# Re-spacing the feed-forward generator beside the attention loop, and a deeper, two-tile ring in the final projection with its last addition moved to GpSimd

A Trainium2 kernel in raw Bass, reviewed for correctness before it was run.

## The reference

~~~python
import numpy as np
import jax
import jax.numpy as jnp
def _softmax(x, axis=-1):
    return jax.nn.softmax(x, axis=axis)
def _gelu(x):
    return jax.nn.gelu(x, approximate=True)
def _silu(x):
    return jax.nn.silu(x)
def _sigmoid(x):
    return jax.nn.sigmoid(x)
def _layernorm(x, axis=-1, eps=1e-05):
    m = jnp.mean(x, axis=axis, keepdims=True)
    v = jnp.var(x, axis=axis, keepdims=True)
    return (x - m) / jnp.sqrt(v + eps)
def _scatter_add(tgt, idx, src, axis=0):
    return tgt.at[idx].add(src)
def _segment_sum(src, seg, n):
    return jax.ops.segment_sum(src, seg, n)
kernel_name = 'mk_prb_d1_jaxref_r4_7dc0e7'
def setup_inputs(seed: int=0):
    np.random.seed(seed)
    _w = jnp.asarray
    def _L0_attn_setup():
        import jax, jax.numpy as jnp
        import numpy as np
        EPS = 1e-05
        NUM_HEADS = 16
        def _yat_dense(x, w, b, alpha):
            dot = x @ w
            dist = jnp.sum(x * x, axis=-1, keepdims=True) + jnp.sum(w * w, axis=0) - 2.0 * dot
            y = dot * dot / (dist + EPS) + b
            dout = w.shape[1]
            scale = (jnp.sqrt(jnp.float32(dout)) / jnp.log(jnp.float32(1 + dout))) ** alpha
            return y * scale
        key = jax.random.key(seed)
        ks = jax.random.split(key, 5)
        B, S, D = (4, 256, 256)
        sc = jnp.float32(1.0 / np.sqrt(D))
        f32 = jnp.float32
        return {'inputs_q': jax.random.normal(ks[0], (B, S, D), f32), 'wq': jax.random.normal(ks[1], (D, D), f32) * sc, 'bq': jnp.zeros((D,), f32), 'aq': jnp.ones((1,), f32), 'wk': jax.random.normal(ks[2], (D, D), f32) * sc, 'bk': jnp.zeros((D,), f32), 'ak': jnp.ones((1,), f32), 'wv': jax.random.normal(ks[3], (D, D), f32) * sc, 'bv': jnp.zeros((D,), f32), 'av': jnp.ones((1,), f32), 'wo': jax.random.normal(ks[4], (D, D), f32) * sc, 'bo': jnp.zeros((D,), f32)}
    _L0_attn_in = _L0_attn_setup()
    def _L0_ffn_setup():
        import jax, jax.numpy as jnp
        import numpy as np
        DIM = 256
        DEPTH = 2
        HEADS = 8
        DIM_HEAD = 64
        WINDOW = 128
        INNER = HEADS * DIM_HEAD
        HID = int(DIM * 4 * 2 / 3)
        B, N = (2, 2048)
        QK_SCALE = 8.0
        def shift_token(t):
            t1, t2 = jnp.split(t, 2, axis=-1)
            t2 = jnp.pad(t2, ((0, 0), (1, 0), (0, 0)))[:, :-1]
            return jnp.concatenate([t1, t2], axis=-1)
        def l2norm(t):
            return t / jnp.clip(jnp.linalg.norm(t, axis=-1, keepdims=True), 1e-12)
        def rotate_half(x):
            x1, x2 = jnp.split(x, 2, axis=-1)
            return jnp.concatenate([-x2, x1], axis=-1)
        def rotary_xpos(q, k):
            n = q.shape[-2]
            half_idx = jnp.arange(0, DIM_HEAD, 2, dtype=jnp.float32)
            inv_freq = 1.0 / 10000.0 ** (half_idx / DIM_HEAD)
            t = jnp.arange(n, dtype=jnp.float32)
            freqs = t[:, None] * inv_freq[None, :]
            freqs = jnp.concatenate([freqs, freqs], axis=-1)
            base = (half_idx + 0.4 * DIM_HEAD) / (1.4 * DIM_HEAD)
            power = (t - n // 2) / float(WINDOW // 2)
            scale = base[None, :] ** power[:, None]
            scale = jnp.concatenate([scale, scale], axis=-1)
            cos, sin = (jnp.cos(freqs), jnp.sin(freqs))
            q = q * cos * scale + rotate_half(q) * sin * scale
            k = k * cos / scale + rotate_half(k) * sin / scale
            return (q, k)
        def local_attention(q, k, v):
            b, h, n, d = q.shape
            w = n // WINDOW
            bq = q.reshape(b, h, w, WINDOW, d) * QK_SCALE
            bk = k.reshape(b, h, w, WINDOW, d)
            bv = v.reshape(b, h, w, WINDOW, d)
            def look_around(t):
                p = jnp.pad(t, ((0, 0), (0, 0), (1, 0), (0, 0), (0, 0)))
                return jnp.concatenate([p[:, :, :w], p[:, :, 1:]], axis=3)
            bk, bv = (look_around(bk), look_around(bv))
            bt = jnp.arange(n).reshape(w, WINDOW)
            btp = jnp.pad(bt, ((1, 0), (0, 0)), constant_values=-1)
            btk = jnp.concatenate([btp[:w], btp[1:]], axis=1)
            sim = jnp.einsum('bhwid,bhwjd->bhwij', bq, bk)
            i = bt[:, :, None]
            j = btk[:, None, :]
            mask = (i < j) | (i > j + WINDOW) | (j == -1)
            sim = jnp.where(mask, -jnp.finfo(sim.dtype).max, sim)
            attn = jax.nn.softmax(sim, axis=-1)
            out = jnp.einsum('bhwij,bhwjd->bhwid', attn, bv)
            return out.reshape(b, h, n, d)
        def _layer(x, wqkv, qs, ksc, wo, lg, lb, w1, b1, w2, b2):
            b, n, _ = x.shape
            h = shift_token(x)
            qkv = h @ wqkv
            q, k, v = jnp.split(qkv, 3, axis=-1)
            to_heads = lambda t: t.reshape(b, n, HEADS, DIM_HEAD).transpose(0, 2, 1, 3)
            q, k, v = (to_heads(q), to_heads(k), to_heads(v))
            q = l2norm(q) * qs
            k = l2norm(k) * ksc
            q, k = rotary_xpos(q, k)
            o = local_attention(q, k, v)
            o = o.transpose(0, 2, 1, 3).reshape(b, n, INNER)
            x = x + o @ wo
            h = shift_token(x)
            mu = h.mean(-1, keepdims=True)
            var = h.var(-1, keepdims=True)
            h = (h - mu) / jnp.sqrt(var + 1e-05) * lg + lb
            h = h @ w1 + b1
            a, g = jnp.split(h, 2, axis=-1)
            h = a * jax.nn.gelu(g, approximate=False)
            x = x + h @ w2 + b2
            return x
        key = jax.random.key(seed)
        ks = jax.random.split(key, 6)
        return {'x': jax.random.normal(ks[0], (B, N, DIM), jnp.float32), 'wqkv': jax.random.normal(ks[1], (DEPTH, DIM, 3 * INNER), jnp.float32) * 0.02, 'q_scale': jnp.ones((DEPTH, DIM_HEAD), jnp.float32), 'k_scale': jnp.ones((DEPTH, DIM_HEAD), jnp.float32), 'wo': jax.random.normal(ks[2], (DEPTH, INNER, DIM), jnp.float32) * 0.02, 'ln_g': jnp.ones((DEPTH, DIM), jnp.float32), 'ln_b': jnp.zeros((DEPTH, DIM), jnp.float32), 'w1': jax.random.normal(ks[3], (DEPTH, DIM, 2 * HID), jnp.float32) * 0.02, 'b1': jnp.zeros((DEPTH, 2 * HID), jnp.float32), 'w2': jax.random.normal(ks[4], (DEPTH, HID, DIM), jnp.float32) * 0.02, 'b2': jnp.zeros((DEPTH, DIM), jnp.float32)}
    _L0_ffn_in = _L0_ffn_setup()
    _d = {'L0_attn_inputs_q': _L0_attn_in['inputs_q'], 'L0_attn_wq': _L0_attn_in['wq'], 'L0_attn_bq': _L0_attn_in['bq'], 'L0_attn_aq': _L0_attn_in['aq'], 'L0_attn_wk': _L0_attn_in['wk'], 'L0_attn_bk': _L0_attn_in['bk'], 'L0_attn_ak': _L0_attn_in['ak'], 'L0_attn_wv': _L0_attn_in['wv'], 'L0_attn_bv': _L0_attn_in['bv'], 'L0_attn_av': _L0_attn_in['av'], 'L0_attn_wo': _L0_attn_in['wo'], 'L0_attn_bo': _L0_attn_in['bo'], 'L0_ffn_wqkv': _L0_ffn_in['wqkv'], 'L0_ffn_q_scale': _L0_ffn_in['q_scale'], 'L0_ffn_k_scale': _L0_ffn_in['k_scale'], 'L0_ffn_wo': _L0_ffn_in['wo'], 'L0_ffn_ln_g': _L0_ffn_in['ln_g'], 'L0_ffn_ln_b': _L0_ffn_in['ln_b'], 'L0_ffn_w1': _L0_ffn_in['w1'], 'L0_ffn_b1': _L0_ffn_in['b1'], 'L0_ffn_w2': _L0_ffn_in['w2'], 'L0_ffn_b2': _L0_ffn_in['b2']}
    _x0 = _d['L0_attn_inputs_q']
    _d['L0_attn_inputs_q'] = jax.random.normal(jax.random.fold_in(jax.random.key(seed), 1), (1, 4096, 256), dtype=_x0.dtype)
    del _x0
    return _d
def reference(L0_attn_inputs_q, L0_attn_wq, L0_attn_bq, L0_attn_aq, L0_attn_wk, L0_attn_bk, L0_attn_ak, L0_attn_wv, L0_attn_bv, L0_attn_av, L0_attn_wo, L0_attn_bo, L0_ffn_wqkv, L0_ffn_q_scale, L0_ffn_k_scale, L0_ffn_wo, L0_ffn_ln_g, L0_ffn_ln_b, L0_ffn_w1, L0_ffn_b1, L0_ffn_w2, L0_ffn_b2):
    def _L0_attn_ref(inputs_q, wq, bq, aq, wk, bk, ak, wv, bv, av, wo, bo):
        import jax, jax.numpy as jnp
        import numpy as np
        EPS = 1e-05
        NUM_HEADS = 16
        def _yat_dense(x, w, b, alpha):
            dot = x @ w
            dist = jnp.sum(x * x, axis=-1, keepdims=True) + jnp.sum(w * w, axis=0) - 2.0 * dot
            y = dot * dot / (dist + EPS) + b
            dout = w.shape[1]
            scale = (jnp.sqrt(jnp.float32(dout)) / jnp.log(jnp.float32(1 + dout))) ** alpha
            return y * scale
        B, S, D = inputs_q.shape
        H = NUM_HEADS
        Dh = D // H
        q = _yat_dense(inputs_q, wq, bq, aq).reshape(B, S, H, Dh)
        k = _yat_dense(inputs_q, wk, bk, ak).reshape(B, S, H, Dh)
        v = _yat_dense(inputs_q, wv, bv, av).reshape(B, S, H, Dh)
        attn = jnp.einsum('bqhd,bkhd->bhqk', q, k)
        sq = attn * attn
        qn = jnp.sum(q * q, axis=-1)
        kn = jnp.sum(k * k, axis=-1)
        nsum = (qn + kn).transpose(0, 2, 1)[..., None]
        w = sq / (nsum - 2.0 * sq + EPS)
        w = jax.nn.softmax(w, axis=-1)
        out = jnp.einsum('bhqk,bkhd->bqhd', w, v).reshape(B, S, D)
        return out @ wo + bo
    def _L0_ffn_ref(x, wqkv, q_scale, k_scale, wo, ln_g, ln_b, w1, b1, w2, b2):
        import jax, jax.numpy as jnp
        import numpy as np
        DIM = 256
        DEPTH = 2
        HEADS = 8
        DIM_HEAD = 64
        WINDOW = 128
        INNER = HEADS * DIM_HEAD
        HID = int(DIM * 4 * 2 / 3)
        B, N = (2, 2048)
        QK_SCALE = 8.0
        def shift_token(t):
            t1, t2 = jnp.split(t, 2, axis=-1)
            t2 = jnp.pad(t2, ((0, 0), (1, 0), (0, 0)))[:, :-1]
            return jnp.concatenate([t1, t2], axis=-1)
        def l2norm(t):
            return t / jnp.clip(jnp.linalg.norm(t, axis=-1, keepdims=True), 1e-12)
        def rotate_half(x):
            x1, x2 = jnp.split(x, 2, axis=-1)
            return jnp.concatenate([-x2, x1], axis=-1)
        def rotary_xpos(q, k):
            n = q.shape[-2]
            half_idx = jnp.arange(0, DIM_HEAD, 2, dtype=jnp.float32)
            inv_freq = 1.0 / 10000.0 ** (half_idx / DIM_HEAD)
            t = jnp.arange(n, dtype=jnp.float32)
            freqs = t[:, None] * inv_freq[None, :]
            freqs = jnp.concatenate([freqs, freqs], axis=-1)
            base = (half_idx + 0.4 * DIM_HEAD) / (1.4 * DIM_HEAD)
            power = (t - n // 2) / float(WINDOW // 2)
            scale = base[None, :] ** power[:, None]
            scale = jnp.concatenate([scale, scale], axis=-1)
            cos, sin = (jnp.cos(freqs), jnp.sin(freqs))
            q = q * cos * scale + rotate_half(q) * sin * scale
            k = k * cos / scale + rotate_half(k) * sin / scale
            return (q, k)
        def local_attention(q, k, v):
            b, h, n, d = q.shape
            w = n // WINDOW
            bq = q.reshape(b, h, w, WINDOW, d) * QK_SCALE
            bk = k.reshape(b, h, w, WINDOW, d)
            bv = v.reshape(b, h, w, WINDOW, d)
            def look_around(t):
                p = jnp.pad(t, ((0, 0), (0, 0), (1, 0), (0, 0), (0, 0)))
                return jnp.concatenate([p[:, :, :w], p[:, :, 1:]], axis=3)
            bk, bv = (look_around(bk), look_around(bv))
            bt = jnp.arange(n).reshape(w, WINDOW)
            btp = jnp.pad(bt, ((1, 0), (0, 0)), constant_values=-1)
            btk = jnp.concatenate([btp[:w], btp[1:]], axis=1)
            sim = jnp.einsum('bhwid,bhwjd->bhwij', bq, bk)
            i = bt[:, :, None]
            j = btk[:, None, :]
            mask = (i < j) | (i > j + WINDOW) | (j == -1)
            sim = jnp.where(mask, -jnp.finfo(sim.dtype).max, sim)
            attn = jax.nn.softmax(sim, axis=-1)
            out = jnp.einsum('bhwij,bhwjd->bhwid', attn, bv)
            return out.reshape(b, h, n, d)
        def _layer(x, wqkv, qs, ksc, wo, lg, lb, w1, b1, w2, b2):
            b, n, _ = x.shape
            h = shift_token(x)
            qkv = h @ wqkv
            q, k, v = jnp.split(qkv, 3, axis=-1)
            to_heads = lambda t: t.reshape(b, n, HEADS, DIM_HEAD).transpose(0, 2, 1, 3)
            q, k, v = (to_heads(q), to_heads(k), to_heads(v))
            q = l2norm(q) * qs
            k = l2norm(k) * ksc
            q, k = rotary_xpos(q, k)
            o = local_attention(q, k, v)
            o = o.transpose(0, 2, 1, 3).reshape(b, n, INNER)
            x = x + o @ wo
            h = shift_token(x)
            mu = h.mean(-1, keepdims=True)
            var = h.var(-1, keepdims=True)
            h = (h - mu) / jnp.sqrt(var + 1e-05) * lg + lb
            h = h @ w1 + b1
            a, g = jnp.split(h, 2, axis=-1)
            h = a * jax.nn.gelu(g, approximate=False)
            x = x + h @ w2 + b2
            return x
        for l in range(DEPTH):
            x = _layer(x, wqkv[l], q_scale[l], k_scale[l], wo[l], ln_g[l], ln_b[l], w1[l], b1[l], w2[l], b2[l])
        return x
    x = L0_attn_inputs_q
    xn = _layernorm(x, axis=-1)
    x = x + _L0_attn_ref(xn, L0_attn_wq, L0_attn_bq, L0_attn_aq, L0_attn_wk, L0_attn_bk, L0_attn_ak, L0_attn_wv, L0_attn_bv, L0_attn_av, L0_attn_wo, L0_attn_bo) + _L0_ffn_ref(xn, L0_ffn_wqkv, L0_ffn_q_scale, L0_ffn_k_scale, L0_ffn_wo, L0_ffn_ln_g, L0_ffn_ln_b, L0_ffn_w1, L0_ffn_b1, L0_ffn_w2, L0_ffn_b2)
    return x
_drawn_inputs = setup_inputs
def setup_inputs(seed=0):
    import zlib
    import numpy as np
    out = dict(_drawn_inputs(seed))
    spreads = {'L0_attn_bq': (0.0, 0.8),
     'L0_attn_bk': (0.0, 0.8),
     'L0_attn_bv': (0.0, 0.1),
     'L0_attn_bo': (0.0, 0.1),
     'L0_ffn_q_scale': (1.0, 0.6),
     'L0_ffn_k_scale': (1.0, 0.6),
     'L0_ffn_ln_g': (1.0, 0.6),
     'L0_ffn_ln_b': (0.0, 0.8),
     'L0_ffn_b1': (0.0, 0.8),
     'L0_ffn_b2': (0.0, 0.1)}
    factors = {'L0_attn_wq': 8.0,
     'L0_attn_wk': 8.0,
     'L0_attn_wv': 8.0,
     'L0_ffn_wqkv': 3.765,
     'L0_ffn_wo': 3.683}
    for name, (base, spread) in spreads.items():
        noise = np.random.default_rng([zlib.crc32(name.encode()), seed]).standard_normal(out[name].shape)
        drawn = base * np.exp(spread * noise) if base else spread * noise
        out[name] = jnp.asarray(drawn.astype(out[name].dtype))
    for name, factor in factors.items():
        out[name] = (out[name] * factor).astype(out[name].dtype)
    return out
~~~

## The kernel before

This version passed the check below.

Parts that the change does not touch are left out, as marked.

~~~python
from contextlib import ExitStack
import numpy as np
import concourse.bass as bass
from concourse import mybir
F32 = mybir.dt.float32
BF16 = mybir.dt.bfloat16
I32 = mybir.dt.int32
ALU = mybir.AluOpType
ACT = mybir.ActivationFunctionType
AX = mybir.AxisListType
P = 128
S, D = 4096, 256
T = S // P
DC = D // P
H, DH = 16, D // 16
VW = 32
EPS = 1e-5
G = 512
NG = S // G
Q_PARTS = (0, 0, 1, 1, 0, 2, 1, 2)
K_PARTS = (0, 1, 0, 1, 2, 0, 2, 1)
NB = len(Q_PARTS)
HALF = S // 2
LAST = -3.0e38
class Engine:
    def __init__(self, nc, ctx, eng, name):
        self.e, self.name, self.n, self.seen = eng, name, 0, {}
        self.sem = ctx.enter_context(nc.semaphore("done_" + name))
# ... lines 29 to 40 left out
class Loads:
    def __init__(self, nc, ctx, name):
        self.name, self.n = name, 0
        self.sem = ctx.enter_context(nc.semaphore("dma_" + name))
# ... lines 45 to 111 left out
def project(M, const, keep, dram):
    nc, pe, act, dve, pool, sp = M.nc, M.pe, M.act, M.dve, M.pool, M.sp
    ident, ones = const["ident"], const["ones"]
    with ExitStack() as ctx:
        def sb(name, shape, dt=F32):
            return ctx.enter_context(nc.sbuf_tensor(name, shape, dt))
# ... lines 118 to 142 left out
        ps = [ctx.enter_context(nc.psum_tensor(f"p1_ps{i}", [P, G], F32)) for i in range(8)]
        xload = []
        x_dram = dram["x"].rearrange("(t p) d -> p t d", p=P)
        for g in range(NG):
# ... lines 147 to 149 left out
            xload[g].n = 16
        wl = M.sems("weights")
        for i, n in enumerate("qkv"):
            wl.did(sp.e.dma_start(w[n][:, :, :], dram["w" + n].rearrange("(c p) n -> p c n", p=P)))
            wl.did(sp.e.dma_start(alpha[:, i:i + 1], dram["a" + n].partition_broadcast(P)))
        for n in "qk":
            for c in range(DC):
                wl.did(sp.e.dma_start(bcol[n][:, c:c + 1],
                                      dram["b" + n][c * P:(c + 1) * P].rearrange("(p a) -> p a", a=1)))
        weights = wl.did(sp.e.dma_start(brow[:, :], dram["bv"].partition_broadcast(P)))
        cleared = pool.did(pool.e.memset(sel[:, :], 1.0))
        pool.after(cleared)
# ... lines 162 to 176 left out
        dve.after(agg)
        ve = dve.did(dve.e.tensor_scalar(mv[:, :, 1], mv[:, :, 1], EPS, None, ALU.add))
        *_, rs = rsqrt(pool, rstd[:, :], mv[:, :, 1], tmp[:, :], ve)
        yat = power_of_constant(M, sb, scale[:, :], alpha[:, :],
                                float(np.log(np.sqrt(np.float32(D)) / np.log(np.float32(1 + D)))), weights)
        dve.after(rs)
        normed, evac, normsq = [], [], []
# ... lines 184 to 187 left out
        for g in range(NG):
            sp.after(normed[4 * g + 3])
            xn_store.did(sp.e.dma_start(dram["xn"].rearrange("(t p) d -> p t d", p=P)[:, 4 * g:4 * g + 4, :],
                                        x[:, 4 * g:4 * g + 4, :]))
        act.after(weights)
        for n in "qkv":
            sqd = act.did(act.e.activation(wsq[n][:, :, :], w[n][:, :, :], ACT.Square))
        pe.after(sqd, const["ready"])
        for i, n in enumerate("qk"):
            for c in range(DC):
# ... lines 198 to 203 left out
        dve.after(sums)
        dve.e.tensor_scalar(wcol[:, :], ps[2][:, 0:64:16], EPS, None, ALU.add)
        wsum = dve.did(dve.e.tensor_scalar(wrow[:, :], ps[3][:, 0:D], EPS, None, ALU.add))
        dve.after(yat)
        bvs = dve.did(dve.e.tensor_scalar(brow[:, :], brow[:, :], scale[:, 2:3], None, ALU.mult))
# ... lines 209 to 213 left out
        xn_norms = xn
        pe.after(const["ready"])
        for g in range(NG):
            for c in range(DC):
                i = (g * DC + c) % 2
                pe.after(evac[g * DC + c - 2] if g * DC + c >= 2 else None)
                for j in range(4):
                    pe.after(normed[4 * g + j])
                    tr = pe.e.transpose(ps[i][:, j * P:(j + 1) * P],
                                        x[:, 4 * g + j, c * P:(c + 1) * P], ident[:, :])
                act.after(pe.did(tr))
                evac.append(act.did(act.e.activation(xT[:, c, g * G:(g + 1) * G], ps[i][:, :], ACT.Copy)))
        zeros = pool.did(pool.e.memset(vaug[:, :, :, DH + 1:VW], 0.0))
        ones_col = pool.did(pool.e.memset(vaug[:, :, :, DH:DH + 1], 1.0))
        vh = []
        def value_dots(t):
# ... lines 230 to 232 left out
            vh.append(cur)
            pe.after(old.get("y"), old.get("sq"), evac[-1], weights)
            for kc in range(DC):
                mm = pe.e.matmul(ps[b][:, 0:D], xT[:, kc, t * P:(t + 1) * P], w["v"][:, kc, :],
# ... lines 237 to 241 left out
        for t in range(T):
# ... lines 243 to 246 left out
            cur["y"] = dve.did(dve.e.scalar_tensor_tensor(out=den[:, b, 0:D], in0=ps[b][:, 0:D], scalar=-2.0,
                                                          in1=wrow[:, :], op0=ALU.mult, op1=ALU.add))
            dve.after(cur["y"])
            dv = dve.did(dve.e.tensor_scalar(den[:, b, 0:D], den[:, b, 0:D], xsq[:, t:t + 1], None, ALU.add))
            dve.after(dv)
            rc = dve.did(dve.e.reciprocal(den[:, b, 0:D], den[:, b, 0:D]))
# ... lines 253 to 257 left out
            cur["v"] = vd = pool.did(pool.e.tensor_tensor(
                vaug[:, t, :, 0:DH], y[:, b, 0:D].rearrange("p (h d) -> p h d", h=H),
                brow[:, :].rearrange("p (h d) -> p h d", h=H), ALU.add))
        vstore = M.stores("values")
        def store_values(h):
# ... lines 263 to 273 left out
        def dots(k):
# ... lines 275 to 278 left out
            old = hist[k - 4] if k >= 4 else valued
            pe.after(old["den"], old["dsq"], evac[g * DC + DC - 1], weights)
            for kc in range(DC):
                mm = pe.e.matmul(dot_ps[k % 4][:, :], w[n][:, kc, c * P:(c + 1) * P], xT[:, kc, cols],
# ... lines 283 to 302 left out
        def distance(k):
            b, cur = k % 2, hist[k]
            dve.after(cur["dot"], cur["dd"], cur["dsq"], (hist[k - 2] if k >= 2 else valued)["y0"])
            cur["den"] = dve.did(dve.e.scalar_tensor_tensor(
                out=den[:, b, :], in0=dot_ps[k % 4][:, :], scalar=-2.0, in1=dd[:, b, :],
                op0=ALU.mult, op1=ALU.add))
        def quotient(k):
            g, i, n, c = blocks[k]
# ... lines 311 to 317 left out
            cur["y"] = dve.did(dve.e.tensor_scalar(y[:, b, :], y[:, b, :], bcol[n][:, c:c + 1],
                                                   scale[:, i:i + 1], ALU.add, ALU.mult))
        def split_high(k):
            b, cur = k % 2, hist[k]
            act.after(cur["y"], hist[k - 2]["stored"] if k >= 2 else None)
            p0 = act.did(act.e.activation(parts[0][:, b, :], y[:, b, :], ACT.Copy))
            pool.after(p0, hist[k - 2]["low"] if k >= 2 else None)
            cur["rest0"] = pool.did(pool.e.tensor_tensor(r1[:, b, :], y[:, b, :], parts[0][:, b, :], ALU.subtract))
        def split_low(k):
# ... lines 327 to 330 left out
            p1 = act.did(act.e.activation(parts[1][:, b, :], r1[:, b, :], ACT.Copy))
            pool.after(p1, hist[k - 2]["stored"] if k >= 2 else None)
            cur["low"] = pool.did(pool.e.tensor_tensor(parts[2][:, b, :], r1[:, b, :], parts[1][:, b, :],
                                                       ALU.subtract))
            sp.after(cur["low"])
            for blk, part in enumerate(part_order[n]):
                cur["stored"] = part_stores[b].did(sp.e.dma_start(
                    dram[n + "stack"][c * hpc:(c + 1) * hpc, blk * DH:(blk + 1) * DH, cols],
                    parts[part][:, b, :]))
# ... lines 340 to 350 left out
        def norm_sums(k):
            nonlocal norm_used
            g, i, n, c = blocks[k]
            if i == 1 and c == DC - 1:
# ... lines 355 to 358 left out
                dve.after(qn)
                norm_used = dve.did(dve.e.tensor_tensor(nsum, nsum, qk_norms[:, 1], ALU.add))
        blocks = [(g, i, n, c) for g in range(NG) for i, n in enumerate("qk") for c in range(DC)]
        for k in range(2):
# ... lines 363 to 382 left out
        dve.after(norm_used)
        quarter = dve.did(dve.e.tensor_scalar(keep["quarter"][:, :, :], nsum_all[:, :, :], EPS, 0.25, ALU.add, ALU.mult))
        dve.after(quarter)
        dve.did(dve.e.tensor_scalar(nsum_all[:, :, :], nsum_all[:, :, :], 0.5, None, ALU.mult))
        M.barrier()
def attend(M, const, keep, dram, psum, ctx, beside=None, pace=0, heads=range(H), tiles=range(T)):
    nc, pe, act, dve, pool, sp = M.nc, M.pe, M.act, M.dve, M.pool, M.sp
    ident = const["ident"]
    half, quarter = keep["half"], keep["quarter"]
    Q4, Q2 = HALF // 4, HALF // 2
    def sb(name, shape, dt=F32):
        return ctx.enter_context(nc.sbuf_tensor(name, shape, dt))
    NW = 3
# ... lines 396 to 401 left out
    r2 = [sb(f"pair_inv{i}", [P, Q2]) for i in range(2)]
    w = [sb(f"weights{i}", [P, S]) for i in range(NW)]
    pt = [sb(f"weights_T{i}", [P, G]) for i in range(3)]
    top = sb("row_top", [P, 4, 2])
    ntop = sb("neg_top_score", [P, 4])
# ... lines 407 to 410 left out
    ho = sb("head_out", [P, T, DH])
    sps, tps, ops = psum["scores"], psum["turn"], psum["out"]
    NQ = sps[0].shape[1]
    JQ = S // NQ
    order = [(h, t) for h in heads for t in tiles]
    N = len(order)
    NT = len(tiles)
# ... lines 418 to 443 left out
    def square(n, j):
        m = JQ * n + j
        act.after(done["qk", n, j], done.get(("turn", 8 * (n - NW) + 8 * j // JQ)))
        done["sq", m] = act.did(act.e.activation(w[n % NW][:, j * NQ:(j + 1) * NQ], sps[m % len(sps)][:, :], ACT.Square))
    def columns(k):
        n, u = divmod(k, 2)
        return w[n % NW][:, u * HALF:(u + 1) * HALF]
    def denominator(k):
        n, u = divmod(k, 2)
        h, t = order[n]
        d = columns(k)
# ... lines 455 to 471 left out
    def finish(k):
        n, u = divmod(k, 2)
        dve.after(done["inv2", k], done.get(("top", k - 1)))
        o3 = columns(k).rearrange("p (a n) -> p a n", a=2)
# ... lines 476 to 483 left out
    def exponentials(n, i):
# ... lines 485 to 487 left out
        done["exp", n, i] = act.did(act.e.activation(o, o, ACT.Exp, bias=ntop[:, n % 4:n % 4 + 1],
                                                     scale=quarter[:, t, h:h + 1]))
    def turn(n, g):
        m = 8 * n + g
        pe.after(done["exp", n, g // 2], done.get(("out_of", m - 2)))
        for j in range(4):
            c = 4 * g + j
            tr = pe.e.transpose(tps[m % 2][:, j * P:(j + 1) * P], w[n % NW][:, c * P:(c + 1) * P], ident[:, :])
        done["turn", m] = pe.did(tr)
    def evacuate(n, g):
        m = 8 * n + g
        act.after(done["turn", m], done.get(("pv", m - 3)))
        done["out_of", m] = act.did(act.e.activation(pt[m % 3][:, :], tps[m % 2][:, :], ACT.Copy))
    def weigh(n, g):
        m = 8 * n + g
        pe.after(done["out_of", m], done.get(("raw", n - 2)))
        for j in range(4):
            keys = (4 * g + j) ^ (Q2 // P)
            mm = pe.e.matmul(ops[n % 2][j * VW:(j + 1) * VW, 0:P], va[(n // NT) % 2][:, keys, :],
                             pt[m % 3][:, j * P:(j + 1) * P], start=(g == 0), stop=(g == 7),
                             skip_group_check=True)
        done["pv", m] = pe.did(mm)
# ... lines 510 to 520 left out
    def normalise(i):
        h, b = heads[i], i % 2
        dve.after(done["raw", (i + 1) * NT - 1], done.get(("scaled", i - 1)))
        rc = dve.did(dve.e.reciprocal(rsum[:, 0:NT], raw[b][:, 0:NT, DH]))
        dve.after(rc, done.get(("stored", i - 1)))
        done["scaled", i] = dve.did(dve.e.tensor_tensor(
            ho[:, 0:NT, :], raw[b][:, 0:NT, 0:DH],
            rsum[:, 0:NT].unsqueeze(2).broadcast_to([P, NT, DH]), ALU.mult))
        sp.after(done["scaled", i])
        done["stored", i] = hs.did(sp.e.dma_start(
            dram["heads"].rearrange("(t p) d -> p t d", p=P)[:, 0:NT, h * DH:(h + 1) * DH], ho[:, 0:NT, :]))
    slot = [0, 0]
# ... lines 533 to 546 left out
    SCORES, SQUARES = 14, 13
    EXPS, TURN, EVACUATE, WEIGH = 9, 10, 11, 12
    TAKE_OUT, FOLD, KEEP = 20, 21, 22
    def piece(m):
        return divmod(m, 8) if 0 <= m < 8 * N else None
    for m in range(SCORES):
        scores(*piece(m))
# ... lines 554 to 559 left out
    for s in range(8 * N + KEEP - 7):
        n, i = divmod(s, 8)
        k = 2 * n + i // 4
        if i == 0 and n + 3 < N:
            load_q(n + 3)
        if i == 0 and n < N and n % NT == min(3, NT - 1) and n // NT + 1 < len(heads):
            load_head(n // NT + 1)
        for step, m in ((turn, s - TURN), (scores, s + SCORES), (weigh, s - WEIGH),
                        (evacuate, s - EVACUATE), (square, s + SQUARES)):
            if piece(m):
# ... lines 570 to 589 left out
FH, FD = 8, 64
INNER = FH * FD
HID = int(D * 4 * 2 / 3)
FC = [(c, min(P, HID - c)) for c in range(0, HID, P)]
DEPTH = 2
WINDOW = 128
QK_SCALE = 8.0
MASKED = -1.0e37
def rope_tables():
# ... lines 599 to 609 left out
    sign = np.where(np.arange(FD) < FD // 2, f(-1.0), f(1.0)).astype(f)
    return np.stack([cos * scale, sin * scale * sign, cos / scale, sin / scale * sign], axis=1).astype(f)
def feed_forward(M, const, dram, ctx, banks):
    nc, pe, act, dve, pool, sp = M.nc, M.pe, M.act, M.dve, M.pool, M.sp
    ident, ones = const["ident"], const["ones"]
    def sb(name, shape, dt=F32):
        return ctx.enter_context(nc.sbuf_tensor("f_" + name, shape, dt))
# ... lines 617 to 659 left out
    m = pool.did(pool.e.affine_select(out=drawn, in_=drawn, compare_op=ALU.is_ge, fill=MASKED, base=WINDOW,
                                      pattern=[[-1, 2 * WINDOW]], channel_multiplier=1))
    pool.after(m, const["ready"])
    pool.e.tensor_copy(mask[:, :], drawn)
    mask_ready = pool.did(pool.e.tensor_copy(ident16[:, :], ident[:, :]))
    nb = len(banks)
    bank_free = [[] for _ in banks]
    bank_at = [0]
    def bank():
# ... lines 669 to 671 left out
        bank_free[i] = []
        return i, banks[i]
    def free(i, *points):
        bank_free[i] = list(points)
    def load_weights(l, after):
# ... lines 677 to 693 left out
        for i, name in ((0, "q_scale"), (2, "k_scale")):
# ... lines 695 to 697 left out
            last = wl.did(sp.e.dma_start(qks[:, i + 1, FD // 2:FD], row[0:FD // 2].partition_broadcast(P)))
        return last
    x_in = [dram["xn"], dram["x_mid"]]
    x_out = [dram["x_mid"], dram["x_ffn"]]
    stored = {}
    loaded = {}
    free_x, free_rope = {}, {}
    jobs = [(l, w) for l in range(DEPTH) for w in range(T)]
    def load_window(i):
        l, w = jobs[i]
        b = i % 2
        sp.after(free_x.get(i - 2), free_rope.get(i - 2), stored.get((l - 1, w)))
        xl[b].did(sp.e.dma_start(x[b][:, :], x_in[l][w * P:(w + 1) * P, :]))
        loaded[i] = xl[b].did(sp.e.dma_start(rope0[b][:, :, :], dram["rope"][w * P:(w + 1) * P, :, :]))
    weights = load_weights(0, [])
    load_window(0)
    prev = {}
    for i, (l, w) in enumerate(jobs):
        b, nbuf = i % 2, (i + 1) % 2
        if w == 0 and l:
            weights = load_weights(l, [pe.last(), act.last(), dve.last(), pool.last()])
            prev_win = {}
        cur = {}
        if i + 1 < len(jobs):
            load_window(i + 1)
        k, ps = bank()
        pe.after(loaded[i], const["ready"])
        for c in range(DC):
            tr = pe.e.transpose(ps[:, c * P:(c + 1) * P], x[b][:, c * P:(c + 1) * P], ident[:, :])
        turned = pe.did(tr)
        if w == 0:
            pool.after(prev.get("qkv2"))
            seam = pool.did(pool.e.memset(xT[b][:, 1, 0:1], 0.0))
        else:
            pool.after(prev["xT"], prev.get("qkv2"))
            seam = pool.did(pool.e.tensor_copy(xT[b][:, 1, 0:1], xT[nbuf][:, 1, P:P + 1]))
        pool.after(weights, loaded[i], prev.get("rotated"))
        roped = pool.did(pool.e.tensor_tensor(rope[:, :, :], rope0[b][:, :, :], qks[:, :, :], ALU.mult))
        free_rope[i] = roped
        yield
        yield
        act.after(turned, prev.get("qkv2"), prev.get("seam"))
        cur["xT"] = act.did(act.e.activation(xT[b][:, :, 1:P + 1], ps[:, 0:DC * P].rearrange("p (c n) -> p c n", c=DC),
                                             ACT.Copy))
        free(k, cur["xT"])
        cur["seam"] = seam
        yield
        def token_proj(part):
            k, ps = bank()
            pe.after(cur["xT"], seam, weights)
            for c in range(DC):
                src = xT[b][:, 0, 1:P + 1] if c == 0 else xT[b][:, 1, 0:P]
                mm = pe.e.matmul(ps[:, :], src, wqkv[:, c, part * INNER:(part + 1) * INNER],
                                 start=(c == 0), stop=(c == DC - 1))
            return k, ps, pe.did(mm)
        kq = [token_proj(0)]
        yield
        kq.append(token_proj(1))
        yield
        yield
        act.after(prev.get("proj"), prev.get("gated"))
        for j, (k, ps, mm) in enumerate(kq):
            act.after(mm)
            got = act.did(act.e.activation(qk[:, j, :], ps[:, :], ACT.Copy))
            sqd = act.did(act.e.activation(tmp[:, j, :], ps[:, :], ACT.Square))
            free(k, sqd)
        yield
        kv = token_proj(2)
        cur["qkv2"] = kv[2]
        dve.after(sqd)
        sm = dve.did(dve.e.tensor_reduce(ssq[:, :], tmp[:, :, :].rearrange("p j (h d) -> p (j h) d", d=FD), AX.X, ALU.add))
        dve.after(sm)
        cl = dve.did(dve.e.tensor_scalar(ssq[:, :], ssq[:, :], 1e-24, None, ALU.max))
        yield
        steps = rsqrt(pool, rinv[:, :], ssq[:, :], rtmp[:, :], cl)
        for _ in range(2):
            inv = next(steps)
        yield
        act.after(kv[2], prev.get("v_free"))
        vdone = act.did(act.e.activation(v[b][:, :], kv[1][:, :], ACT.Copy))
        free(kv[0], vdone)
        for inv in steps:
            pass
        pool.after(inv, prev.get("exps"))
        qscale = pool.did(pool.e.tensor_scalar(scale_q[:, :], rinv[:, 0:FH], QK_SCALE, None, ALU.mult))
        yield
        hf = FD // 2
        q3, k3 = (qk[:, j, :].rearrange("p (h d) -> p h d", d=FD) for j in range(2))
        tq, tk = (tmp[:, j, :].rearrange("p (h d) -> p h d", d=FD) for j in range(2))
        cosq, sinq, cosk, sink = (rope[:, i, :].unsqueeze(1).broadcast_to([P, FH, FD]) for i in range(4))
        dve.after(got, sm, roped)
        dve.e.tensor_tensor(tq[:, :, 0:hf], q3[:, :, hf:FD], sinq[:, :, 0:hf], ALU.mult)
        swapped = dve.did(dve.e.tensor_tensor(tq[:, :, hf:FD], q3[:, :, 0:hf], sinq[:, :, hf:FD], ALU.mult))
        pool.after(got)
        scaled = pool.did(pool.e.tensor_tensor(k3, k3, rinv[:, FH:].unsqueeze(2).broadcast_to([P, FH, FD]), ALU.mult))
        yield
        dve.after(swapped)
        straight = dve.did(dve.e.tensor_tensor(q3, q3, cosq, ALU.mult))
        dve.after(straight)
        rot = [dve.did(dve.e.tensor_tensor(qk[:, 0, :], qk[:, 0, :], tmp[:, 0, :], ALU.add))]
        pool.after(scaled, sm)
        pool.e.tensor_tensor(tk[:, :, 0:hf], k3[:, :, hf:FD], sink[:, :, 0:hf], ALU.mult)
        swapped = pool.did(pool.e.tensor_tensor(tk[:, :, hf:FD], k3[:, :, 0:hf], sink[:, :, hf:FD], ALU.mult))
        yield
        pool.after(swapped)
        straight = pool.did(pool.e.tensor_tensor(k3, k3, cosk, ALU.mult))
        pool.after(straight)
        rot.append(pool.did(pool.e.tensor_tensor(qk[:, 1, :], qk[:, 1, :], tmp[:, 1, :], ALU.add)))
        yield
        yield
        turned = []
        for j in range(2):
            k, ps = bank()
            pe.after(rot[j])
            for c in range(FH // 2):
                tr = pe.e.transpose(ps[:, c * P:(c + 1) * P], qk[:, j, c * P:(c + 1) * P], ident[:, :])
            turned.append((k, ps, pe.did(tr)))
        cur["rotated"] = rot[1]
        yield
        yield
        for j, dst in ((0, qT), (1, kT[b])):
            k, ps, tr = turned[j]
            act.after(tr, prev.get("sims"))
            tdone = act.did(act.e.activation(dst[:, :, :], ps[:, :].rearrange("p (c n) -> p c n", n=P), ACT.Copy))
            free(k, tdone)
        cur["kT"] = tdone
        yield
        lo = WINDOW if w == 0 else 0
        for hp in range(0, FH // 2, 2):
            sims = [bank() for _ in range(2)]
            pe.after(tdone, mask_ready)
            for k, ps in sims:
                pe.e.matmul(ps[:, :].rearrange("p (c n) -> p c n", c=2)[:, :, lo:], ident16[:, :],
# ... lines 831 to 862 left out
        blocks = [(h, u) for h in range(FH) for u in ((0, 1) if w else (1,))]
        place = {}
        tfree = {}
        groups = [blocks[q:q + 4] for q in range(0, len(blocks), 4)]
        for q0 in range(0, len(groups), 2):
            pend = []
            for q in range(q0, min(q0 + 2, len(groups))):
                k, ps = bank()
                pe.after(ex)
                for z, (h, u) in enumerate(groups[q]):
                    tr = pe.e.transpose(ps[:, z * P:(z + 1) * P], s[:, h, u * P:(u + 1) * P], ident[:, :])
                    place[h, u] = (q, z)
                pend.append((q, k, ps, pe.did(tr)))
            cur["s_free"] = pend[-1][3]
            yield
            yield
            for q, k, ps, tr in pend:
                act.after(tr, prev.get("proj"), turned[1][2])
                tdone = act.did(act.e.activation(sT[q][:, :], ps[:, :], ACT.Copy))
                free(k, tdone)
            yield
        k, ps = bank()
        pe.after(tdone, vdone, prev.get("vdone"))
        for h in range(FH):
            us = (0, 1) if w else (1,)
            for u in us:
                q, z = place[h, u]
                vv = v[nbuf] if u == 0 else v[b]
                mm = pe.e.matmul(ps[:, h * FD:(h + 1) * FD], sT[q][:, z * P:(z + 1) * P], vv[:, h * FD:(h + 1) * FD],
                                 start=(u == us[0]), stop=(u == us[-1]))
        cur["pv"] = cur["v_free"] = pv = pe.did(mm)
        cur["vdone"] = vdone
        dve.after(ex)
        cur["rsi"] = rsd = dve.did(dve.e.reciprocal(rsi[:, :], rs[:, :]))
        yield
        yield
        dve.after(pv, rsd)
        od = dve.did(dve.e.tensor_tensor(o[:, :].rearrange("p (h d) -> p h d", d=FD),
                                         ps[:, :].rearrange("p (h d) -> p h d", d=FD),
                                         rsi[:, :].unsqueeze(2).broadcast_to([P, FH, FD]), ALU.mult))
        free(k, od)
        yield
        k, ps = bank()
        pe.after(od)
        for c in range(INNER // P):
            tr = pe.e.transpose(ps[:, c * P:(c + 1) * P], o[:, c * P:(c + 1) * P], ident[:, :])
        cur["o_free"] = tr_ = pe.did(tr)
        yield
        yield
        act.after(tr_, pv)
        otd = act.did(act.e.activation(oT[:, :, :], ps[:, :].rearrange("p (c n) -> p c n", n=P), ACT.Copy))
        free(k, otd)
        yield
        k, ps = bank()
        pe.after(otd, weights)
        for c in range(INNER // P):
            mm = pe.e.matmul(ps[:, 0:D], oT[:, c, :], wo[:, c, :], start=(c == 0), stop=(c == INNER // P - 1))
        cur["proj"] = proj = pe.did(mm)
        yield
        yield
        dve.after(proj, loaded[i], prev.get("x1_free2"), prev.get("x2"))
        cur["x1"] = x1d = dve.did(dve.e.tensor_tensor(x1[b][:, :], ps[:, 0:D], x[b][:, :], ALU.add))
        free(k, x1d)
        free_x[i] = x1d
        sp.after(x1d, prev.get("normed"))
        shift_sem.did(sp.e.dma_start(hs[1:P, :], x1[b][0:P - 1, D // 2:D]))
        if w == 0:
            pool.after(prev.get("normed"))
            z = pool.did(pool.e.memset(hs[0:1, :], 0.0))
            shifted = (shift_sem.name, shift_sem.sem, shift_sem.n)
        else:
            z = None
            shifted = shift_sem.did(sp.e.dma_start(hs[0:1, :], x1[nbuf][P - 1:P, D // 2:D]))
        yield
        dve.after(shifted, z, x1d, prev.get("agg"))
        dve.e.bn_stats(st[:, 0, :], x1[b][:, 0:D // 2])
        bs = dve.did(dve.e.bn_stats(st[:, 1, :], hs[:, :]))
        dve.after(bs)
        cur["agg"] = ag = dve.did(dve.e.bn_aggr(mv[:, :], st[:, :, :]))
        dve.after(ag)
        ve = dve.did(dve.e.tensor_scalar(mv[:, 1:2], mv[:, 1:2], EPS, None, ALU.add))
        yield
        for r in rsqrt(pool, lr[:, :], mv[:, 1:2], lt[:, :], ve):
            pass
        yield
        yield
        dve.after(r, prev.get("hn_free"))
        dve.e.tensor_scalar(hn[:, 0:D // 2], x1[b][:, 0:D // 2], mv[:, 0:1], lr[:, :], ALU.subtract, ALU.mult)
        cur["normed"] = hd = dve.did(dve.e.tensor_scalar(hn[:, D // 2:D], hs[:, :], mv[:, 0:1], lr[:, :],
                                                         ALU.subtract, ALU.mult))
        yield
        k, ps = bank()
        pe.after(hd)
        for c in range(DC):
            tr = pe.e.transpose(ps[:, c * P:(c + 1) * P], hn[:, c * P:(c + 1) * P], ident[:, :])
        cur["hn_free"] = tr_ = pe.did(tr)
        yield
        yield
        act.after(tr_, weights, prev.get("up"))
        for c in range(DC):
            htd = act.did(act.e.activation(hT[:, c, :], ps[:, c * P:(c + 1) * P], ACT.Identity,
                                           bias=lgb[:, 1, c:c + 1], scale=lgb[:, 0, c:c + 1]))
        free(k, htd)
        yield
        def up(ps, at, part, q):
            c0, mc = FC[q]
            for c in range(DC):
                mm = pe.e.matmul(ps[0:mc, at * P:(at + 1) * P], w1[:, c, part * HID + c0:part * HID + c0 + mc],
                                 hT[:, c, :], start=(c == 0), stop=(c == DC - 1))
            return mm
        per = G // P
        (ka, pa), (kb, pb) = bank(), bank()
# ... lines 975 to 984 left out
        yield
        act.after(gates, cur["proj"], weights)
        for q, (c0, mc) in enumerate(FC):
            ps, at = (pa, q) if q < per else (pb, q - per)
# ... lines 989 to 999 left out
        def gate(ps, at, q):
            c0, mc = FC[q]
            return dve.did(dve.e.scalar_tensor_tensor(
                out=hh[0:mc, q, :], in0=ps[0:mc, at * P:(at + 1) * P], scalar=b1[0:mc, 0, q:q + 1],
                in1=gel[0:mc, q, :], op0=ALU.add, op1=ALU.mult))
        dve.after(ge, prev.get("down"))
        for q in early:
            gd = gate(pb, len(FC) - per + q, q)
        free(kb, gd)
        yield
        dve.after(late)
        for q in range(len(early), len(FC)):
            gd = gate(ps, q - len(early), q)
        cur["gated"] = gd
        free(k, gd)
        yield
        k, ps = bank()
        pe.after(gd)
        for c, (c0, mc) in enumerate(FC):
            if c == len(FC) // 2:
                yield
            pe.e.matmul(ps[:, 0:D], hh[0:mc, c, :], w2[0:mc, c, :], start=(c == 0), stop=False)
        cur["down"] = dn = pe.did(pe.e.matmul(ps[:, 0:D], ones[0:1, :], b2[0:1, :], start=False, stop=True))
        yield
        yield
        dve.after(dn, stored.get(jobs[i - 2] if i >= 2 else None))
        cur["x2"] = xd = dve.did(dve.e.tensor_tensor(x2[b][:, :], ps[:, 0:D], x1[b][:, :], ALU.add))
        free(k, xd)
        sp.after(xd)
        stored[l, w] = xs[b].did(sp.e.dma_start(x_out[l][w * P:(w + 1) * P, :], x2[b][:, :]))
        cur["x1_free2"] = shifted
        prev = cur
        yield
def finish_all(M, const, dram):
    nc, pe, act, dve, pool, sp = M.nc, M.pe, M.act, M.dve, M.pool, M.sp
    with ExitStack() as ctx:
        def sb(name, shape, dt=F32):
            return ctx.enter_context(nc.sbuf_tensor("o_" + name, shape, dt))
        NBUF = 4
        wo, bo = sb("wo", [P, DC, D]), sb("bo", [P, D])
        xa = [sb(f"x{i}", [P, 3, D]) for i in range(NBUF)]
        hT = [sb(f"hT{i}", [P, DC * P]) for i in range(2)]
        pt = [ctx.enter_context(nc.psum_tensor(f"o_t{i}", [P, G], F32)) for i in range(2)]
        po = [ctx.enter_context(nc.psum_tensor(f"o_o{i}", [P, G], F32)) for i in range(2)]
        wl = M.sems("o_weights")
        tl = [M.sems(f"o_x{i}") for i in range(NBUF)]
        ol = [M.stores(f"out{i}") for i in range(NBUF)]
        wl.did(sp.e.dma_start(wo[:, :, :], dram["wo"].rearrange("(c p) n -> p c n", p=P)))
        weights = wl.did(sp.e.dma_start(bo[:, :], dram["bo"].partition_broadcast(P)))
        loaded, stored, turned, tdone, proj, d1 = {}, {}, {}, {}, {}, {}
        def load(t):
            b = t % NBUF
            sp.after(stored.get(t - NBUF))
            for i, n in enumerate(("heads", "x", "x_ffn")):
                loaded[t] = tl[b].did(sp.e.dma_start(xa[b][:, i, :], dram[n][t * P:(t + 1) * P, :]))
        for t in range(2):
            load(t)
        for t in range(T):
            if t + 2 < T:
                load(t + 2)
            b = t % NBUF
            pe.after(loaded[t], tdone.get(t - 2))
            for c in range(DC):
                tr = pe.e.transpose(pt[t % 2][:, c * P:(c + 1) * P], xa[b][:, 0, c * P:(c + 1) * P], const["ident"][:, :])
            turned[t] = pe.did(tr)
            act.after(turned[t], proj.get(t - 2))
            tdone[t] = act.did(act.e.activation(hT[t % 2][:, :], pt[t % 2][:, 0:DC * P], ACT.Copy))
            pe.after(tdone[t], d1.get(t - 2), weights)
            for c in range(DC):
                mm = pe.e.matmul(po[t % 2][:, 0:D], hT[t % 2][:, c * P:(c + 1) * P], wo[:, c, :],
                                 start=(c == 0), stop=(c == DC - 1))
            proj[t] = pe.did(mm)
            dve.after(proj[t], weights, loaded[t])
            d1[t] = dve.did(dve.e.tensor_tensor(xa[b][:, 0, :], po[t % 2][:, 0:D], bo[:, :], ALU.add))
            dve.after(d1[t])
            d2 = dve.did(dve.e.tensor_tensor(xa[b][:, 0, :], xa[b][:, 0, :], xa[b][:, 1, :], ALU.add))
            dve.after(d2)
            d3 = dve.did(dve.e.tensor_tensor(xa[b][:, 0, :], xa[b][:, 0, :], xa[b][:, 2, :], ALU.add))
            sp.after(d3)
            stored[t] = ol[b].did(sp.e.dma_start(dram["out"][t * P:(t + 1) * P, :], xa[b][:, 0, :]))
        M.barrier()
PACE = 0.953
def build(nc, dram):
    with ExitStack() as ctx:
        M = Machine(nc, ctx)
        ident = ctx.enter_context(nc.sbuf_tensor("ident", [P, P], F32))
        ones = ctx.enter_context(nc.sbuf_tensor("ones", [P, P], F32))
        cleared = M.pool.did(M.pool.e.memset(ident[:, :], 0.0))
        M.pool.e.memset(ones[:, :], 1.0)
        M.pool.after(cleared)
        ready = M.pool.did(M.pool.e.affine_select(out=ident[:, :], in_=ident[:, :], compare_op=ALU.not_equal,
                                                  fill=1.0, base=0, pattern=[[-1, P]], channel_multiplier=1))
        const = {"ident": ident, "ones": ones, "ready": ready}
        with ExitStack() as both:
            keep = {k: both.enter_context(nc.sbuf_tensor("norms_" + k, [P, T, H], F32)) for k in ("half", "quarter")}
            project(M, const, keep, dram)
            def banks(name, n, cols=G):
                return [both.enter_context(nc.psum_tensor(f"{name}_ps{i}", [P, cols], F32)) for i in range(n)]
            psum = {"scores": banks("scores", 2), "turn": banks("turn", 2),
                    "out": banks("out", 2)}
            second = feed_forward(M, const, dram, both, banks("second", 2))
            attend(M, const, keep, dram, psum, both, second, PACE)
            for _ in second:
                pass
            M.barrier()
        finish_all(M, const, dram)
_BRANCH1 = {"x": "L0_attn_inputs_q", "wo": "L0_attn_wo", "bo": "L0_attn_bo"}
_BRANCH1.update({k + n: f"L0_attn_{k}{n}" for k in "wba" for n in "qkv"})
_BRANCH2 = {"wqkv": "L0_ffn_wqkv", "q_scale": "L0_ffn_q_scale", "k_scale": "L0_ffn_k_scale",
            "wo2": "L0_ffn_wo", "ln_g": "L0_ffn_ln_g", "ln_b": "L0_ffn_ln_b", "w1": "L0_ffn_w1",
            "b1": "L0_ffn_b1", "w2": "L0_ffn_w2", "b2": "L0_ffn_b2"}
_SCRATCH = {"xn": ((S, D), F32), "x_mid": ((S, D), F32), "x_ffn": ((S, D), F32), "heads": ((S, D), F32),
            "qstack": ((H, P, S), BF16), "kstack": ((H, P, S), BF16), "values": ((H, P, T * VW), F32)}
def kernel(**inputs):
    import concourse.bacc as _bacc
    from concourse.bass_utils import run_bass_kernel_spmd as _run
    nc = _bacc.Bacc("TRN2", target_bir_lowering=False, num_devices=1)
    arrays, dram = {}, {}
# ... lines 1118 to 1121 left out
    for name, a in arrays.items():
        dram[name[3:]] = nc.dram_tensor(name, a.shape, F32, kind="ExternalInput").ap()
    for name, (shape, dt) in _SCRATCH.items():
        dram[name] = nc.dram_tensor("scratch_" + name, shape, dt, kind="Internal").ap()
    dram["out"] = nc.dram_tensor("out", (S, D), F32, kind="ExternalOutput").ap()
    build(nc, dram)
    r = _run(nc, [arrays], core_ids=[0])
    return r.results[0]["out"].reshape(1, S, D)
~~~

## The change

The feed-forward branch is a generator advanced inside the attention loop. Three more `yield`s give its DVE steps more distance from the results they wait for, and `PACE` rises to 1 so the longer generator still ends with the attention. `finish_all` now moves two token tiles per DMA through six buffers, with four groups loaded ahead. The next tile's transpose is issued before the current tile's projection, and the last of the three additions goes to GpSimd so that VectorE has less to do.

~~~diff
--- before.py
+++ after.py
@@ -763,8 +763,9 @@
             free(k, sqd)
         yield
         kv = token_proj(2)
         cur["qkv2"] = kv[2]
+        yield
         dve.after(sqd)
         sm = dve.did(dve.e.tensor_reduce(ssq[:, :], tmp[:, :, :].rearrange("p j (h d) -> p (j h) d", d=FD), AX.X, ALU.add))
         dve.after(sm)
         cl = dve.did(dve.e.tensor_scalar(ssq[:, :], ssq[:, :], 1e-24, None, ALU.max))
@@ -895,8 +896,9 @@
         dve.after(ex)
         cur["rsi"] = rsd = dve.did(dve.e.reciprocal(rsi[:, :], rs[:, :]))
         yield
         yield
+        yield
         dve.after(pv, rsd)
         od = dve.did(dve.e.tensor_tensor(o[:, :].rearrange("p (h d) -> p h d", d=FD),
                                          ps[:, :].rearrange("p (h d) -> p h d", d=FD),
                                          rsi[:, :].unsqueeze(2).broadcast_to([P, FH, FD]), ALU.mult))
@@ -932,8 +934,9 @@
             shifted = (shift_sem.name, shift_sem.sem, shift_sem.n)
         else:
             z = None
             shifted = shift_sem.did(sp.e.dma_start(hs[0:1, :], x1[nbuf][P - 1:P, D // 2:D]))
+        yield
         yield
         dve.after(shifted, z, x1d, prev.get("agg"))
         dve.e.bn_stats(st[:, 0, :], x1[b][:, 0:D // 2])
         bs = dve.did(dve.e.bn_stats(st[:, 1, :], hs[:, :]))
@@ -1034,11 +1037,11 @@
     nc, pe, act, dve, pool, sp = M.nc, M.pe, M.act, M.dve, M.pool, M.sp
     with ExitStack() as ctx:
         def sb(name, shape, dt=F32):
             return ctx.enter_context(nc.sbuf_tensor("o_" + name, shape, dt))
-        NBUF = 4
+        NBUF, PER = 6, 2
         wo, bo = sb("wo", [P, DC, D]), sb("bo", [P, D])
-        xa = [sb(f"x{i}", [P, 3, D]) for i in range(NBUF)]
+        xa = [sb(f"x{i}", [P, 3, PER, D]) for i in range(NBUF)]
         hT = [sb(f"hT{i}", [P, DC * P]) for i in range(2)]
         pt = [ctx.enter_context(nc.psum_tensor(f"o_t{i}", [P, G], F32)) for i in range(2)]
         po = [ctx.enter_context(nc.psum_tensor(f"o_o{i}", [P, G], F32)) for i in range(2)]
         wl = M.sems("o_weights")
@@ -1046,40 +1049,52 @@
         ol = [M.stores(f"out{i}") for i in range(NBUF)]
         wl.did(sp.e.dma_start(wo[:, :, :], dram["wo"].rearrange("(c p) n -> p c n", p=P)))
         weights = wl.did(sp.e.dma_start(bo[:, :], dram["bo"].partition_broadcast(P)))
         loaded, stored, turned, tdone, proj, d1 = {}, {}, {}, {}, {}, {}
-        def load(t):
-            b = t % NBUF
-            sp.after(stored.get(t - NBUF))
+        def rows(name, g):
+            return dram[name].rearrange("(t p) d -> p t d", p=P)[:, g * PER:(g + 1) * PER, :]
+        def load(g):
+            b = g % NBUF
+            sp.after(stored.get(g - NBUF))
             for i, n in enumerate(("heads", "x", "x_ffn")):
-                loaded[t] = tl[b].did(sp.e.dma_start(xa[b][:, i, :], dram[n][t * P:(t + 1) * P, :]))
-        for t in range(2):
-            load(t)
+                loaded[g] = tl[b].did(sp.e.dma_start(xa[b][:, i, :, :], rows(n, g)))
+        def turn(t):
+            g, j = divmod(t, PER)
+            pe.after(loaded[g], tdone.get(t - 2))
+            for c in range(DC):
+                tr = pe.e.transpose(pt[t % 2][:, c * P:(c + 1) * P], xa[g % NBUF][:, 0, j, c * P:(c + 1) * P],
+                                    const["ident"][:, :])
+            turned[t] = pe.did(tr)
+        AHEAD = NBUF - 2
+        for g in range(AHEAD):
+            load(g)
+        turn(0)
         for t in range(T):
-            if t + 2 < T:
-                load(t + 2)
-            b = t % NBUF
-            pe.after(loaded[t], tdone.get(t - 2))
-            for c in range(DC):
-                tr = pe.e.transpose(pt[t % 2][:, c * P:(c + 1) * P], xa[b][:, 0, c * P:(c + 1) * P], const["ident"][:, :])
-            turned[t] = pe.did(tr)
+            g, j = divmod(t, PER)
+            b = g % NBUF
+            total = xa[b][:, 0, j, :]
             act.after(turned[t], proj.get(t - 2))
             tdone[t] = act.did(act.e.activation(hT[t % 2][:, :], pt[t % 2][:, 0:DC * P], ACT.Copy))
+            if t + 1 < T:
+                turn(t + 1)
             pe.after(tdone[t], d1.get(t - 2), weights)
             for c in range(DC):
                 mm = pe.e.matmul(po[t % 2][:, 0:D], hT[t % 2][:, c * P:(c + 1) * P], wo[:, c, :],
                                  start=(c == 0), stop=(c == DC - 1))
             proj[t] = pe.did(mm)
-            dve.after(proj[t], weights, loaded[t])
-            d1[t] = dve.did(dve.e.tensor_tensor(xa[b][:, 0, :], po[t % 2][:, 0:D], bo[:, :], ALU.add))
+            dve.after(proj[t], weights, loaded[g])
+            d1[t] = dve.did(dve.e.tensor_tensor(total, po[t % 2][:, 0:D], bo[:, :], ALU.add))
             dve.after(d1[t])
-            d2 = dve.did(dve.e.tensor_tensor(xa[b][:, 0, :], xa[b][:, 0, :], xa[b][:, 1, :], ALU.add))
-            dve.after(d2)
-            d3 = dve.did(dve.e.tensor_tensor(xa[b][:, 0, :], xa[b][:, 0, :], xa[b][:, 2, :], ALU.add))
-            sp.after(d3)
-            stored[t] = ol[b].did(sp.e.dma_start(dram["out"][t * P:(t + 1) * P, :], xa[b][:, 0, :]))
+            d2 = dve.did(dve.e.tensor_tensor(total, total, xa[b][:, 1, j, :], ALU.add))
+            pool.after(d2)
+            d3 = pool.did(pool.e.tensor_tensor(total, total, xa[b][:, 2, j, :], ALU.add))
+            if j == PER - 1:
+                sp.after(d3)
+                stored[g] = ol[b].did(sp.e.dma_start(rows("out", g), xa[b][:, 0, :, :]))
+                if g + AHEAD < T // PER:
+                    load(g + AHEAD)
         M.barrier()
-PACE = 0.953
+PACE = 1
 def build(nc, dram):
     with ExitStack() as ctx:
         M = Machine(nc, ctx)
         ident = ctx.enter_context(nc.sbuf_tensor("ident", [P, P], F32))
~~~

## The check

The check is the build for the chip, then a run in the instruction-level simulator with its race detector on. The run must end, and the outputs must be finite and agree with the reference within bounds. The ways it can end:

A. it passes
B. a data race: two accesses to the same memory (SBUF, PSUM or DRAM) that nothing orders, a PSUM bank conflict among them
C. a semaphore race: a wait that different increments can meet, or an increment or clear that is not ordered with a wait and can change what the wait sees
D. deadlock or hang: instructions wait on each other for ever, whether the build finds the cycle, the simulator stops, or the run times out
E. NaN or inf turns up in an output or on the way
F. wrong values: finite, but they differ from the reference by more than the check allows
G. a read of memory that was never written or still holds another tile's data, or an access out of bounds
H. the build refuses the kernel: no space, an operand or instruction that the hardware rules do not allow, or a check of the builder such as low-precision accumulation
I. the chip stops the program with an error

## The review, before the run

**Ring of `xa` in `finish_all`.** There are 32 tiles in 16 groups over six buffers. Groups 0–3 are loaded up front. At the end of group g, `load(g + AHEAD)` fills buffer (g+4)%6, last held by group g-2. `sp.after(stored.get(g - NBUF))` inside `load` then means `stored[g-2]`, which is the right owner. For g=0 and 1 this is None, and buffers 4 and 5 are fresh.

The store of a group follows `sp.after(d3)` of j=1. The pool counter also contains the d3 of j=0, so both halves are final. Every reader of the buffer precedes that store:
- The transposes come before `turned`, `tdone` and `proj`, and so before d1.
- d2 reads slice 1 and comes before d3.
- d3 itself reads slice 2.

**GpSimd addition.** `pool.after(d2)` is its only wait. DVE had already waited on `loaded[g]` before d1, so the DMA of slice 2 is ordered transitively. d1 overwrites `total`, which `turn(t)` read. `dve.after(proj[t], ...)` closes that, because `proj[t]` waited on `tdone[t]`, which waited on `turned[t]`. `turn(t+1)` reads j=1 and d1 writes j=0, so the bytes are disjoint. GpSimd touches only SBUF here; d1, which reads PSUM, stays on DVE.

**PSUM.** `turn(t+1)` writes `pt[(t+1)%2]` after `tdone[t-1]`, while ACT reads the other bank. The matmul writes `po[t%2]` after `d1[t-2]`. `hT[t%2]` is rewritten after `proj[t-2]`. Four one-bank tensors, no sharing.

**Semaphore counts.** Each `tl[b]` gets 3×16 = 48 per group, and `loaded[g]` holds the count after the third DMA. The next load on that semaphore is issued after a store that follows both the PE and DVE waits, so no wait can be met by a later trip. `ol[b]` increments again only after SP has waited for the previous store: load(10) waits store 4, and load(15) waits store 9. `M.barrier()` closes the tail as before. There are four more semaphores than before.

**Deadlock.** PE now issues `turn(t+1)` before the matmul of t. It needs `loaded[(t+1)//2]`, issued at least three groups earlier on SP, and `tdone[t-1]`, already emitted. Every wait names an instruction emitted earlier, so no cycle can form. The same holds for the generator.

**Shapes, space and numerics.** `rows(...)` gives [128, 2, 256], matching `xa[b][:, i, :, :]`; `project` already uses the same view for `xn`. `xa` takes 6×6 KiB = 36 KiB per partition after the large scope is released. The addition order (projection + bias, x, x_ffn) and fp32 are unchanged.

**The new `yield`s.** This is the place that deserves the least trust. The order inside the generator is fixed, so bank rotation and `free` are unchanged. However, an ordering previously supplied by an attention wait could vanish. The exposed pairs:
- `ssq`, `rinv`: the previous pool reads precede rot[1], then the PE transposes and `prev["proj"]`, before the ACT writes that lead to `sm`.
- `tmp`: `pool.after(scaled, sm)` and `dve.after(got, sm, roped)` protect the reduction's reads.
- `rope`: the previous DVE reads are covered by the pool's later wait on the previous window's `ve`.
- `o`, `rsi`: this window's `pv` follows the previous transposes of `o` on PE. DVE's own wait on `x1d` covers the old `od`.
- `hs`: DMA writes wait on `prev.get("normed")`, and DVE waits on `shifted` and `z`.
- `x1`: `prev.get("x1_free2")` and `prev.get("x2")` cover the DMA and DVE readers.
- Weights of layer 1: all four `last()` points are taken when the reload is emitted.

Each has an explicit chain inside the generator. The sims, exponentials and middle of the up projection are omitted, so a small doubt stays there.

**Pace.** The attention loop has 4096+15 = 4111 steps. The old 0.953 gives about 3918 advances, and three more yields over 64 windows add 192, which fits a pace of 1. Whatever is left is drained by `for _ in second`.

Chances: A 92%, B 4%, C 1%, D 1%, E 0.3%, F 0.7%, G 0.3%, H 0.6%, I 0.1%.

Forecast: A

## The result

The version passed the check.

## Which parts matter

Each of these was run through the same check:

- the change without its part at lines 767 to 767 (from `dve.after(sqd)`) of the kernel before: passed the check
- the change without its part at lines 1072 to 1081 (from `dve.after(proj[t], weights, loaded[t])`) of the kernel before: was refused by the build ("AssertionError: tensor_tensor free size mismatch: AP[0] has 512 elements per partition, AP[1] has 256 elements per partition /   line 1139, in kernel: build(nc, dram) /   line 1117, in build: finish_all(M, const, dram)")

## Why

In the passing run the race detector found nothing unordered in the whole change. The chains below are read from the code, and the two partial runs add little.

**The `xa` ring.** 32 tiles in pairs make 16 groups over six buffers. At the end of group g the loop runs `load(g + AHEAD)` with `AHEAD = NBUF - 2` = 4. Inside, `sp.after(stored.get(g - NBUF))` then refers to the store of group g-2, the buffer's last owner. For groups 4 and 5 it is None, and their buffers are fresh. That store was issued after `sp.after(d3)` of the second tile, so every access to the old contents is behind it: transposes, d1, d2 and d3. Keying `stored` by tile while looking it up by group would give None or the wrong store (not run).

**The move to GpSimd.** d2 and d3 both write `total`, now from two engines. `pool.after(d2)` orders them, and `sp.after(d3)` now names a pool point. The slice that d3 reads from DMA is covered through `dve.after(proj[t], weights, loaded[g])`, which precedes d1 and d2. Had `dve.after(d2)` stayed with the addition moved, nothing would order GpSimd behind d2 (not run).

**The early transpose.** `turn(t + 1)` waits on `tdone.get(t - 2)` with its own argument, so it waits for tdone of tile t-1, already emitted. ACT meanwhile reads the other `pt` bank. The lookup is a `.get`, so a key not yet entered yields None and the wait vanishes silently. A call two tiles ahead, placed before the line that fills `tdone[t]`, would let PE overwrite a `pt` bank that ACT has not read (not run).

**Semaphores.** Each `tl[b]` gains 48 per group. Its next load follows a store that lies behind both PE's and DVE's waits on the previous count. `ol[b]` is also safe: `load(g)` made SP wait for store g-6 before store g is issued.

**Deadlock.** In the printed code every wait names an increment emitted earlier, so no cycle can form there. More `yield`s and the new `PACE` shift where generator instructions fall among the attention's, but keep the order within each branch.

**The `yield`s.** Their visible hand-offs carry explicit waits: `dve.after(sqd)`, `dve.after(pv, rsd)`, `dve.after(shifted, z, x1d, prev.get("agg"))`. The new `yield`s neither add nor reorder a `bank()` call, so the two-bank rotation is unchanged. Shared tiles also hold: for example, ACT squares into `tmp` in the next window after `act.after(prev.get("proj"), prev.get("gated"))`.

**What the runs decide.** Without the `yield` before `dve.after(sqd)` the version still passed, so that spacing is not needed for correctness. With the old additions, store and `PACE` (line 1081) left in place the build refused: `xa[b][:, 0, :]` now spans 2 × 256 = 512 elements against 256 from PSUM. That shows the new layout and the new loop body belong together. It stopped before any simulation, so it says nothing about the ordering of the GpSimd addition.

**Not settled.** The other two `yield`s, `PACE = 1` and the GpSimd move were not run apart. The omitted lines, including the code that uses `pace` and the bodies of `after` and `did`, are vouched for by the passing runs, not by reading. No run above shows a gain in speed.

## On a chip

No chip run is shown, so timing on the device is open. By the Trainium skill's SBUF page, a DVE instruction with two SBUF inputs, such as d2, contends with a GpSimd instruction that reads SBUF, such as d3; that can cost time but does not disturb the order the waits set. Whether the move and the longer spacing pay off rests on nothing shown.

## The review in hindsight

The forecast was right. The deciding step was following one `xa` buffer through its whole life: load, transposes, the three additions, store, reload. The review then checked with real group numbers that `stored.get(g - NBUF)` names the previous owner. It also asked what replaces DVE's own order once d3 leaves that engine, and found `pool.after(d2)` plus the earlier DVE wait on `loaded[g]`.

It rightly put its remaining doubt on the `yield`s, where an attention wait might have been supplying an order by accident, and closed the visible pairs one by one.

Two claims were looser than the rest. The pace count, "The old 0.953 gives about 3918 advances", assumes how `attend` uses `pace`, and that code is omitted; the forecast did not need it, since `for _ in second` drains whatever remains. And "issued at least three groups earlier" does not fit groups 0, 1 and 2, which are loaded before the loop starts; the point it served, that the load is emitted first, still holds.

## What to carry to other kernels

When an operation moves to another engine, list every order the old engine's own waits gave it, towards its inputs and towards whoever reads its result, and find the line that now gives each one. When a ring changes from one tile to a group per slot, check that the owner lookup, the load and the store all use the group index, and that every view of the buffer follows the new shape; here old views on the new buffer were refused by the build. Where waits come from `dict.get`, confirm the key is already filled at that point in code order, because a missing key means no wait.
